# A change to a kernel

A Trainium2 kernel in Tile for eight cores. Each change is traced through the code before it is run; then its result is given, and at the end why.

## The inputs

From the reference program:

~~~python
kernel_name = 'mk_seq_preln_d1_jaxref_r8_8ba3ef'
~~~

The reference program's inputs, by name, type and shape, before any split over the cores:

~~~text
L0_attn_x: bfloat16 [4, 1024, 128]
L0_attn_Wq: bfloat16 [128, 128]
L0_attn_bq: bfloat16 [128]
L0_attn_Wk: bfloat16 [128, 128]
L0_attn_bk: bfloat16 [128]
L0_attn_Wv: bfloat16 [128, 128]
L0_attn_bv: bfloat16 [128]
L0_attn_Wo: bfloat16 [128, 128]
L0_attn_bo: bfloat16 [128]
L0_ffn_Wg: bfloat16 [128, 8]
L0_ffn_Ws1: bfloat16 [128, 256]
L0_ffn_Ws3: bfloat16 [128, 256]
L0_ffn_Ws2: bfloat16 [256, 128]
L0_ffn_We1: bfloat16 [8, 128, 256]
L0_ffn_We3: bfloat16 [8, 128, 256]
L0_ffn_We2: bfloat16 [8, 256, 128]
~~~

## The kernel

This version passes the check below.

~~~python
from contextlib import ExitStack
import ml_dtypes
import numpy as np
from concourse import bass, mybir
BF = mybir.dt.bfloat16
FH = mybir.dt.float16
F32 = mybir.dt.float32
ACT = mybir.ActivationFunctionType
ALU = mybir.AluOpType
ENG = mybir.EngineType
EPS = 1e-5
H, NS = 16, 4
SAFE = 39000.0
Y_LAG = 7
PV_NEAR = 18
LEAD = 3
WARM = 2
P_LAG = 1
SCALE = 1.0 / float(np.sqrt(8.0))
def input_shard_spec():
    return {"L0_attn_x": (("core_a", "core_b"), None, None)}
def kernel(tc, ins, outs):
    nc = tc.nc
    out = outs[0]
    x = ins["L0_attn_x"]
    par = nc.gpsimd.partition_id() & 1
    par_pe = {}
    k = np.arange(128)[:, None]
    i = np.arange(64)[None, :]
    masks = np.stack([np.where(k <= 2 * i + p, 1.0, 0.0) for p in range(2)], 0).astype(ml_dtypes.bfloat16)
    mask_d = nc.inline_tensor(masks, name="causal_masks")
    c = np.arange(256)[None, :]
    keeps = np.stack([np.where(c <= 2 * k + p, 1.0, 0.0) for p in range(2)], 0).astype(ml_dtypes.bfloat16)
    keep_d = nc.inline_tensor(keeps, name="causal_keep")
    k_scr = nc.dram_tensor("k_scr", [128, 1024], FH)
    q_scr = nc.dram_tensor("q_scr", [128, NS * 128], FH)
    v_scr = nc.dram_tensor("v_scr", [H, 1024, 8], BF)
    hm = np.zeros((128, H, 128), np.float16)
    for h in range(H):
        hm[8 * h : 8 * h + 8, h, :] = 1.0
    hm_d = nc.inline_tensor(hm, name="head_masks")
    with ExitStack() as st:
        cp = st.enter_context(tc.sbuf_pool(name="const", bufs=1))
        wk = st.enter_context(tc.sbuf_pool(name="work", bufs=2))
        pp = st.enter_context(tc.sbuf_pool(name="probs", bufs=12))
        sm = st.enter_context(tc.sbuf_pool(name="small", bufs=4))
        psA = st.enter_context(tc.psum_pool(name="psA", bufs=1))
        ps_stack = st.enter_context(ExitStack())
        psS = ps_stack.enter_context(tc.psum_pool(name="psS", bufs=3))
        psF = []
        tl = st.enter_context(tc.sbuf_pool(name="tail", bufs=14))
        sl = st.enter_context(tc.sbuf_pool(name="slow", bufs=1))
        x4 = st.enter_context(tc.sbuf_pool(name="x2", bufs=1))
        x_sb = cp.tile([128, 8, 128], BF, name="x_sb")
        xv = x[0].rearrange("(s p) d -> p s d", p=128)
        identt = cp.tile([128, 128], BF, name="ident")
        idht = cp.tile([128, 128], FH, name="idh")
        ident, idh = identt[:], idht[:]
        wraw = cp.tile([128, 4, 128], BF, name="wraw")
        bqk = cp.tile([128, 2], BF, name="bqk")
        hmask = cp.tile([128, H, 128], FH, name="hmask")
        bvo = cp.tile([128, 2, 128], BF, name="bvo")
        cmask = cp.tile([128, 64], BF, name="cmask")
        xq = cp.tile([128, NS, 128], BF, name="xq")
        wg = cp.tile([128, 8], BF, name="wg")
        w1 = cp.tile([128, 9, 256], BF, name="w1")
        w3 = cp.tile([128, 9, 256], BF, name="w3")
        w2 = cp.tile([128, 9, 2, 128], BF, name="w2")
        def attn_in(nm):
            return ins["L0_attn_" + nm]
        def ffn_in(nm):
            return ins["L0_ffn_" + nm]
        nc.sync.dma_start(out=x_sb[:, 0:2, :], in_=xv[:, 0:2, :])
        nc.scalar.dma_start(out=wraw[:, 0, :], in_=attn_in("Wq")[:, :])
        nc.sync.dma_start(out=wraw[:, 1, :], in_=attn_in("Wk")[:, :])
        nc.sync.dma_start(out=bqk[:, 0:1], in_=attn_in("bq")[:, None])
        nc.sync.dma_start(out=bqk[:, 1:2], in_=attn_in("bk")[:, None])
        nc.sync.dma_start(out=x_sb[:, 2:4, :], in_=xv[:, 2:4, :])
        nc.sync.dma_start(out=hmask[:, 0:8, :], in_=hm_d[:, 0:8, :])
        nc.sync.dma_start(out=hmask[:, 8:16, :], in_=hm_d[:, 8:16, :])
        nc.sync.dma_start(out=wraw[:, 2, :], in_=attn_in("Wv")[:, :])
        nc.sync.dma_start(out=bvo[:, 0, :], in_=attn_in("bv")[None, :].to_broadcast([128, 128]))
        nc.sync.dma_start(out=x_sb[:, 4:8, :], in_=xv[:, 4:8, :])
        nc.sync.dma_start(out=wraw[:, 3, :], in_=attn_in("Wo")[:, :])
        nc.sync.dma_start(out=bvo[:, 1, :], in_=attn_in("bo")[None, :].to_broadcast([128, 128]))
        nc.sync.dma_start(out=wg[:], in_=ffn_in("Wg")[:, :])
        nc.sync.dma_start(out=w1[:, 8, :], in_=ffn_in("Ws1")[:, :])
        nc.sync.dma_start(out=w3[:, 8, :], in_=ffn_in("Ws3")[:, :])
        nc.sync.dma_start(out=w2[:, 8], in_=ffn_in("Ws2").rearrange("(c f) d -> f c d", f=128))
        nc.sync.dma_start(out=w1[:, 0:8, :], in_=ffn_in("We1").rearrange("e d f -> d e f"))
        nc.sync.dma_start(out=w3[:, 0:8, :], in_=ffn_in("We3").rearrange("e d f -> d e f"))
        for c in range(2):
            nc.sync.dma_start(out=w2[:, 0:8, c, :], in_=ffn_in("We2").rearrange("e (c f) d -> c f e d", f=128)[c])
        nhalf = cp.tile([128, 8], F32, name="nhalf")
        inv_e = cp.tile([128, 8], F32, name="inv_e")
        qall = cp.tile([128, NS, 128], FH, name="qall")
        ones = cp.tile([128, 128], FH, name="ones")
        same_head = cp.tile([128, 128], FH, name="same_head")
        aslow = cp.tile([128, NS, H, 8], FH, name="aslow")
        flag = cp.tile([128, 1], mybir.dt.int32, name="flag")
        aall = cp.tile([128, NS, H, 8], FH, name="aall")
        vaug = cp.tile([128, 8, H, 9], BF, name="vaug")
        bqkf = cp.tile([128, 2], F32, name="bqkf")
        wT = cp.tile([128, 3, 128], BF, name="wT")
        woT = cp.tile([128, 128], FH, name="woT")
        epst = cp.tile([128, 1], F32, name="epst")
        xn = cp.tile([128, 8, 128], FH, name="xn")
        xT = cp.tile([128, 8, 128], FH, name="xT")
        kT = cp.tile([128, 8, 128], FH, name="kT")
        qm = [cp.tile([128, H, 128], FH, name=f"qm{j}") for j in range(NS)]
        mv = cp.tile([128, 8, 2], F32, name="mv")
        rstd = cp.tile([128, 8], F32, name="rstd")
        xb = cp.tile([128, NS, 128], F32, name="xb")
        osb = [cp.tile([128, 128], BF, name=f"osb{j}") for j in range(NS)]
        every = [cp.tile([128, 8, 128], BF, name=f"every{j}") for j in range(NS)]
        xTq = xT[:].rearrange("p s t -> p (s t)").rearrange("p (j i t) -> p j i t", j=NS, t=2)
        sched = ExitStack()
        sched.enter_context(tc.manual_schedule(engines={ENG.PE, ENG.Activation, ENG.DVE, ENG.Pool}))
        def bn(src, mvt):
            stt = sm.tile([128, 6], F32, name="bnst")
            nc.vector.bn_stats(stt[:], src)
            nc.vector.bn_aggr(mvt, stt[:])
        sts = {}
        def p_stats1(j):
            sts[j] = sm.tile([128, 2, 6], F32, name="bnst2")
            for n in range(2):
                nc.vector.bn_stats(sts[j][:, n, :], x_sb[:, 2 * j + n, :])
        def p_stats2(j):
            for n in range(2):
                nc.vector.bn_aggr(mv[:, 2 * j + n, :], sts[j][:, n, :])
        def p_stats(j):
            p_stats1(j)
            p_stats2(j)
        def p_rstd_pool(j):
            sl = slice(2 * j, 2 * j + 2)
            ve = sm.tile([128, 2], F32, name="ve")
            nc.vector.tensor_scalar_add(ve[:], mv[:, sl, 1], EPS)
            nc.gpsimd.tensor_tensor(rstd[:, sl], ve[:], nhalf[:, 0:2], ALU.pow)
        def p_xn(j, eng):
            for s in (2 * j, 2 * j + 1):
                eng.tensor_scalar(xn[:, s, :], x_sb[:, s, :], mv[:, s, 0:1], rstd[:, s : s + 1], ALU.subtract, ALU.mult)
        def p_slot():
            return psA.tile([128, 512], F32, tag="misc", name="pro")
        def p_xT_mm(j, slot=None):
            pt = (p_slot() if slot is None else slot)[:, 0:128].bitcast(FH).rearrange("p (s t) -> p s t", s=2)
            for s in (2 * j, 2 * j + 1):
                nc.tensor.transpose(pt[:, s - 2 * j, :], xn[:, s, :], idh)
            return pt
        def p_xT_cp(j, pt):
            nc.vector.tensor_copy(xT[:, 2 * j : 2 * j + 2, :], pt)
        def p_qk_mm(j, slot=None):
            pk = (p_slot() if slot is None else slot)
            nc.tensor.matmul(pk[:, 0:128], wT[:, 0, :], xTq[:, j, :, bass.ds(par_pe[0], 1)], start=True, stop=True)
            nc.tensor.matmul(pk[:, 256:512], wT[:, 1, :], xT[:, 2 * j : 2 * j + 2, :], start=True, stop=True)
            return pk
        def p_qk_cp(j, pk):
            nc.vector.tensor_scalar_add(qall[:, j, :], pk[:, 0:128], bqkf[:, 0:1])
        def p_kT(j, pk, eng):
            kp = pk[:, 256:512].rearrange("p (s t) -> p s t", s=2)
            kt = kT[:, 2 * j : 2 * j + 2, :]
            if eng is nc.scalar:
                nc.scalar.activation(kt, kp, ACT.Identity, bias=bqkf[:, 1:2])
            else:
                eng.tensor_scalar_add(kt, kp, bqkf[:, 1:2])
        def p_qm(j, eng, h0, n):
            eng.tensor_tensor(qm[j][:, h0 : h0 + n, :], qall[:, j, :].unsqueeze(1).to_broadcast([128, n, 128]), hmask[:, h0 : h0 + n, :], ALU.mult)
        def p_v_mm(j, slot=None):
            pv_ = (p_slot() if slot is None else slot)[:, 256:512].rearrange("p (s t) -> p s t", s=2)
            for s in (2 * j, 2 * j + 1):
                nc.tensor.matmul(pv_[:, s - 2 * j, :], xT[:, s, :], wT[:, 2, :], start=True, stop=True)
            return pv_
        def p_v_cp(j, pv_):
            for s in (2 * j, 2 * j + 1):
                nc.vector.tensor_tensor(
                    vaug[:, s, :, 0:8],
                    pv_[:, s - 2 * j, :].rearrange("p (h d) -> p h d", h=H),
                    bvo[:, 0, :].rearrange("p (h d) -> p h d", h=H),
                    ALU.add,
                )
        def p_wT_mm(n, slot=None):
            pw = (p_slot() if slot is None else slot)[:, 128:192].bitcast(BF)
            nc.tensor.transpose(pw, wraw[:, n, :], ident)
            return pw
        def p_wT_cp(n, pw):
            nc.vector.tensor_copy(woT[:] if n == 3 else wT[:, n, :], pw)
        units = []
        for j in range(NS):
            order = [2 * j, 2 * j + 1] + list(range(2 * j))
            for kb in order:
                if kb == 2 * j + 1:
                    units.append((j, kb, list(range(16)), 64))
                else:
                    units.append((j, kb, list(range(8)), 0))
                    units.append((j, kb, list(range(8, 16)), 0))
        n_u = len(units)
        s_tiles, p_tiles, pv_t = {}, {}, {}
        last_of = {j: max(u for u in range(n_u) if units[u][0] == j) for j in range(NS)}
        pv_left = {j: sum(len(un[2]) for un in units if un[0] == j) for j in range(NS)}
        pv_first = {j: True for j in range(NS)}
        def e_qk(u):
            j, kb, heads, c0 = units[u]
            n = len(heads)
            s = psS.tile([128, 1024], F32, tag="S", name="S")
            s_tiles[u] = s
            for g in range(2):
                hs = heads[g * n // 2 : (g + 1) * n // 2]
                nc.tensor.matmul(
                    s[:, 512 * g : 512 * (g + 1)], kT[:, kb, :], qm[j][:, hs[0] : hs[-1] + 1, c0:128], start=True, stop=True
                )
        late = []
        def mask(p, n, eng):
            for g in range(0, n, 8):
                ph = p[:, g : g + 8, 0:64]
                eng.tensor_tensor(ph, ph, cmask[:].unsqueeze(1).to_broadcast([128, 8, 64]), ALU.mult)
        def e_exp(u):
            j, kb, heads, c0 = units[u]
            n, w = len(heads), 128 - c0
            p = pp.tile([128, n, w], BF, tag="P", name="P")
            p_tiles[u] = p
            nc.scalar.activation(p[:], s_tiles.pop(u)[:].rearrange("p (h q) -> p h q", h=n), ACT.Exp, scale=SCALE)
            if kb >= 2 * j:
                if kb == 2 * NS - 1:
                    late.append(lambda: mask(p, n, nc.vector))
                else:
                    mask(p, n, nc.gpsimd)
        def e_pv(u):
            j, kb, heads, c0 = units[u]
            if j not in pv_t:
                pv_t[j] = psA.tile([128, H, 9], F32, tag="pv", name="pv")
            p = p_tiles.pop(u)
            for a, h in enumerate(heads):
                pv_left[j] -= 1
                nc.tensor.matmul(
                    pv_t[j][c0:128, h, :], p[:, a, :], vaug[:, kb, h, :], start=pv_first[j], stop=pv_left[j] == 0, skip_group_check=True
                )
                pv_first[j] = False
        x1s, x2Ts, ys = {}, {}, {}
        def normalise(j):
            pv = pv_t[j]
            rl = sm.tile([128, H], F32, name="rl")
            return [
                lambda: nc.vector.reciprocal(rl[:], pv[:, :, 8]),
                lambda: nc.vector.tensor_tensor(aall[:, j], pv[:, :, 0:8], rl[:].unsqueeze(2).to_broadcast([128, H, 8]), ALU.mult),
            ]
        gates, wlast, scaled_Ts = {}, [], []
        def e_gate(key):
            gates[key][0] -= 1
            if gates[key][0]:
                return
            _, pg, ex = gates.pop(key)
            nc.scalar.activation(ex[:], pg[:, :, 0:2], ACT.Exp, scale=-1.0)
        def g_slot_post(js, tag, last):
            n, j0 = len(js), js[0]
            def bank(shape, dt, name):
                return psA.tile(shape, dt, tag=tag, name=name)
            def small(shape, name):
                return sm.tile(shape, F32, name=name + str(n))
            yield [lambda: patch(j0, n)]
            pt = bank([128, n, 128], FH, "pat")
            for i in range(n):
                nc.tensor.transpose(pt[:, i, :], aall[:, j0 + i].rearrange("p h d -> p (h d)"), idh)
            yield None
            aT = wk.tile([128, n, 128], FH, name=f"aT{n}")
            yield [lambda: nc.vector.tensor_copy(aT[:], pt[:])]
            po = bank([128, n, 128], F32, "po")
            for i in range(n):
                nc.tensor.matmul(po[:, i, :], aT[:, i, :], woT[:], start=True, stop=True)
            yield None
            x1 = x4.tile([128, n, 128], F32, name=f"x1_{n}")
            mv2 = small([128, n, 2], "mv2")
            stt = small([128, n, 6], "bnst")
            ve = small([128, n], "ve2")
            for i in range(n):
                x1s[j0 + i] = x1[:, i, :]
            yield (
                [lambda: nc.vector.tensor_tensor(x1[:], po[:], xb[:, j0 : j0 + n, :], ALU.add)]
                + [lambda i=i: nc.vector.bn_stats(stt[:, i, :], x1[:, i, :]) for i in range(n)]
                + [lambda i=i: nc.vector.bn_aggr(mv2[:, i, :], stt[:, i, :]) for i in range(n)]
                + [lambda: nc.vector.tensor_scalar_add(ve[:], mv2[:, :, 1], EPS)]
            )
            r2 = small([128, n], "r2")
            nc.gpsimd.tensor_tensor(r2[:], ve[:], nhalf[:, 0:n], ALU.pow)
            yield None
            if not last:
                yield []
                yield None
            if not last:
                yield []
                yield None
            xn2 = wk.tile([128, n, 128], FH, name=f"xn2_{n}")
            yield [
                lambda i=i: nc.vector.tensor_scalar(
                    xn2[:, i, :], x1[:, i, :], mv2[:, i, 0:1], r2[:, i : i + 1], ALU.subtract, ALU.mult
                )
                for i in range(n)
            ]
            pt2 = bank([128, n, 128], FH, "pt2")
            for i in range(n):
                nc.tensor.transpose(pt2[:, i, :], xn2[:, i, :], idh)
            yield None
            x2T = x4.tile([128, n, 9, 128], FH, name=f"x2T{n}")
            for i in range(n):
                x2Ts[j0 + i] = x2T[:, i]
            yield [lambda: nc.vector.tensor_copy(x2T[:, :, 8, :], pt2[:])]
            pg = bank([128, n, 8], F32, "pg")
            for i in range(n):
                nc.tensor.matmul(pg[:, i, :], x2T[:, i, 8, :], wg[:], start=True, stop=True)
            yield None
            ex = small([128, n, 2], "ex")
            m8 = small([128, n, 8], "m8")
            mt = small([128, n, 8], "mt")
            rest = small([128, n, 8], "rest")
            keep = small([128, n, 8], "keep")
            k0 = small([128, n, 8], "k0")
            k1 = small([128, n, 8], "k1")
            den = small([128, n], "den")
            rden = small([128, n], "rden")
            wgt = sm.tile([128, n, 8], F32 if last else FH, name=f"wgt{n}")
            lg = small([128, n, 8], "lg")
            def wide(t, c):
                return t[:, :, c : c + 1].to_broadcast([128, n, 8])
            first = [lambda: nc.vector.tensor_copy(lg[:], pg[:])]
            first += [lambda i=i: nc.vector.max(m8[:, i, :], lg[:, i, :]) for i in range(n)]
            if last:
                first.append(lambda: nc.gpsimd.tensor_tensor(ex[:, 0], inv_e[:, 0:2], m8[:, 0, 0:2], ALU.pow))
            else:
                gates[tag] = [2, m8, ex]
            first += [lambda: nc.vector.memset(mt[:, :, 2:8], 3.0e38), lambda: nc.vector.tensor_copy(mt[:, :, 0:2], m8[:, :, 0:2])]
            first += [lambda i=i: nc.vector.match_replace(rest[:, i, :], mt[:, i, :], lg[:, i, :], -3.0e38) for i in range(n)]
            first += [
                lambda: nc.vector.tensor_tensor(keep[:], lg[:], rest[:], ALU.is_gt),
                lambda: nc.vector.tensor_tensor(k0[:], lg[:], wide(m8, 0), ALU.is_equal),
                lambda: nc.vector.tensor_tensor(k0[:], k0[:], keep[:], ALU.mult),
                lambda: nc.vector.tensor_tensor(k1[:], keep[:], k0[:], ALU.subtract),
            ]
            if last:
                for i in range(0, len(first), 2):
                    yield first[i : i + 2]
                    yield None
            else:
                yield first
                yield None
            if not last:
                yield []
                yield None
            ops = [
                lambda: nc.vector.tensor_scalar(ex[:], ex[:], 1.0e37, 1.0, ALU.min, ALU.add),
                lambda: nc.vector.tensor_tensor(den[:], ex[:, :, 0], ex[:, :, 1], ALU.add),
                *([lambda: nc.vector.tensor_scalar_mul(den[:], den[:], 3.0)] if last else []),
                lambda: nc.vector.tensor_tensor(k0[:], k0[:], wide(ex, 1), ALU.mult),
                lambda: nc.vector.tensor_tensor(k1[:], k1[:], wide(ex, 0), ALU.mult),
                lambda: nc.vector.reciprocal(rden[:], den[:]),
                lambda: nc.vector.tensor_tensor(k0[:], k0[:], k1[:], ALU.add),
                lambda: nc.vector.tensor_tensor(wgt[:], k0[:], rden[:].unsqueeze(2).to_broadcast([128, n, 8]), ALU.mult),
            ]
            if last:
                wlast.append(wgt)
                for i in range(0, len(ops), 2):
                    yield ops[i : i + 2]
                    yield None
                return
            xs = [x4.tile([128, 8, 128], FH, name=f"xs{i}") for i in range(n)]
            def scaled(i, c, eng):
                es = slice(4 * c, 4 * c + 4)
                eng.tensor_tensor(
                    xs[i][:, es, :],
                    xn2[:, i, :].unsqueeze(1).to_broadcast([128, 4, 128]),
                    wgt[:, i, es].unsqueeze(2).to_broadcast([128, 4, 128]),
                    ALU.mult,
                )
            def half(i, c, pt3):
                nc.vector.tensor_copy(x2T[:, i, 4 * c : 4 * c + 4, :], pt3[:, 4 * c : 4 * c + 4, :])
            def scaled_T(i):
                if i < 1:
                    pt3 = bank([128, 8, 128], FH, "pt3")
                else:
                    pt3 = psF[0].tile([128, 8, 128], FH, tag="J", bufs=5, name="pt3")
                for e in range(8):
                    nc.tensor.transpose(pt3[:, e, :], xs[i][:, e, :], idh)
                return [lambda c=c: half(i, c, pt3) for c in range(2)]
            yield ops
            yield None
            yield [
                lambda i=i, c=c, g=g: scaled(i, c, g)
                for i, c, g in [
                    (0, 0, nc.vector),
                    (0, 1, nc.gpsimd),
                    (1, 0, nc.vector),
                    (1, 1, nc.gpsimd),
                    (2, 0, nc.gpsimd),
                    (2, 1, nc.gpsimd),
                ]
            ]
            scaled_Ts.extend(lambda i=i: scaled_T(i) for i in range(n))
            yield None
        def mm_h(o, j, e):
            for f in range(2):
                nc.tensor.matmul(o[:, f, :], w1[:, e, 128 * f : 128 * f + 128], x2Ts[j][:, 8, :], start=True, stop=True)
        def mm_g(o, j, e):
            for f in range(2):
                nc.tensor.matmul(o[:, f, :], w3[:, e, 128 * f : 128 * f + 128], x2Ts[j][:, 8 if j == NS - 1 else e, :], start=True, stop=True)
        jobs = [(j, 8) for j in range(NS - 1)] + [(j, e) for j in range(NS - 2) for e in range(8)]
        order = [8] + list(range(8))
        mix = [NS - 1] * LEAD + [NS - 2, NS - 1] * (9 - LEAD) + [NS - 2] * (LEAD - 1)
        left = {NS - 2: list(range(8)), NS - 1: list(order)}
        jobs += [(j, left[j].pop(0)) for j in mix]
        j_tiles, j_silu, j_prod = {}, {}, {}
        def f_hg(k):
            s = psF[0].tile([128, 2, 2, 128], F32, tag="J", bufs=5, name="hg")
            j_tiles[k] = s
            mm_h(s[:, 0], *jobs[k])
            mm_g(s[:, 1], *jobs[k])
        def f_silu(k):
            a = tl.tile([128, 2, 128], BF, tag="tsilu", name="tsilu")
            j_silu[k] = a
            nc.scalar.activation(a[:], j_tiles[k][:, 0], ACT.Silu)
        def f_prod(k):
            b = tl.tile([128, 2, 128], BF, tag="tprod", name="tprod")
            j_prod[k] = b
            if k in on_pool:
                gs = tl.tile([128, 2, 128], BF, tag="tgate", name="tgate")
                nc.scalar.copy(gs[:], j_tiles.pop(k)[:, 1])
                nc.gpsimd.tensor_tensor(b[:], gs[:], j_silu.pop(k)[:], ALU.mult)
            else:
                nc.vector.tensor_tensor(b[:], j_tiles.pop(k)[:, 1], j_silu.pop(k)[:], ALU.mult)
        def y_at(j, e):
            if j < NS - 1 or e == 8:
                if "all" not in y_t:
                    y_t["all"] = psA.tile([128, NS, 128], F32, tag="misc", name="yall")
                return "all", y_t["all"][:, j, :]
            c = e % 2
            if c not in y_t:
                if c:
                    y_t[c] = psF[0].tile([128, 4, 128], F32, tag="Y", bufs=1, name="ylast1")
                else:
                    y_t[c] = psA.tile([128, 4, 128], F32, tag="pv", name="ylast0")
            return e, y_t[c][:, e // 2, :]
        def f_y(k):
            j, e = jobs[k]
            b = j_prod.pop(k)
            key, dst = y_at(j, e)
            first = final = True
            if key == "all":
                y_left[0] -= 1
                first, final = key not in y_open, not y_left[0]
                y_open.add(key)
            for f in range(2):
                nc.tensor.matmul(dst, b[:, f, :], w2[:, e, f, :], start=first and f == 0, stop=final and f == 1, skip_group_check=True)
        acc = {}
        def f_out(k):
            j, e = jobs[k]
            if j == NS - 1:
                src = y_at(j, e)[1]
                sc = 1.0 / 3.0 if e == 8 else wlast[0][:, 0, e : e + 1]
                lane = e % 2
                dst = tl.tile([128, 128], F32, tag="acc", name="acc")
                if e == 1:
                    nc.vector.tensor_scalar(dst[:], src, sc, None, ALU.mult)
                else:
                    prev = x1s[j] if e == 8 else acc[lane][:]
                    nc.vector.scalar_tensor_tensor(dst[:], src, sc, prev, ALU.mult, ALU.add)
                acc[lane] = dst
                if e == 7:
                    nc.vector.tensor_tensor(osb[j][:], acc[0][:], acc[1][:], ALU.add)
                    send(j)
            elif e == 7:
                nc.vector.scalar_tensor_tensor(osb[j][:], y_t["all"][:, j, :], 1.0 / 3.0, x1s[j], ALU.mult, ALU.add)
                send(j)
        y_t, y_open = {}, set()
        y_left = [sum(j < NS - 1 or e == 8 for j, e in jobs)]
        on_pool = {k for k in range(len(jobs) - 4) if k % 2 and k >= 7}
        def stage(name, queue):
            r = pe_phase(name, queue)
            if state[name] == "dve" and queue:
                r = pe_phase(name, queue)
            return r
        def phase2():
            while posts:
                for op in stage("posts", posts):
                    op()
                for key in list(gates):
                    e_gate(key)
            for dl, v in sorted(pend_pv):
                if v == n_u - 1:
                    dummy = psS.tile([128, 1024], F32, tag="S", name="dummy")
                    for _ in range(WARM):
                        nc.tensor.matmul(dummy[:, 0:512], warm[:, 0:128], warm[:], start=True, stop=True)
                    ps_stack.close()
                    psF.append(st.enter_context(tc.psum_pool(name="psF", bufs=1, reuse_waits="tile")))
                    f_hg(0)
                    f_hg(1)
                    f_hg(2)
                e_pv(v)
            ops = scaled_Ts[0]()
            for op in ops:
                op()
            tail = [g_slot_post([NS - 1], "pv", True)]
            state["tail"] = "dve"
            n_j = len(jobs)
            for op in normalise(NS - 1):
                op()
            done_y = done_out = 0
            k = 0
            while done_out < n_j:
                outs_ready = done_y
                for _ in range(2):
                    if done_y < n_j and (done_y <= k - Y_LAG or k >= n_j + P_LAG):
                        f_y(done_y)
                        done_y += 1
                if 3 <= k < n_j:
                    f_hg(k)
                chain, chain3 = [], []
                if k % 2 == 0:
                    chain3 = stage("tail", tail)
                if k in (0, 8):
                    chain = scaled_Ts[1 if k == 0 else 2]()
                if k < n_j:
                    f_silu(k)
                while done_out < outs_ready:
                    f_out(done_out)
                    done_out += 1
                for op in chain3:
                    op()
                for op in chain:
                    op()
                if 0 <= k - P_LAG < n_j:
                    f_prod(k - P_LAG)
                k += 1
        ov = out.rearrange("b (j p t) d -> j p b t d", j=NS, t=2)
        def send(j):
            inc = cc.remote_dma_broadcast_einops(every[j][:], osb[j][:], remote_sem=cc.sems[j], repeat="R p f -> S p R f")
            cc.wait_inc(cc.sems[j], inc, acquire=[every[j][:]])
            nc.sync.dma_start(out=ov[j], in_=every[j][:].rearrange("p (b t) d -> p b t d", t=2))
        cc = st.enter_context(tc.collective(replica_groups=[list(range(8))], shared_outs=[e[:] for e in every], sems=NS))
        warm = cp.tile([128, 512], FH, name="warm")
        par_pe[0] = nc.tensor.partition_id() & 1
        nc.vector.memset(warm[:], 0.0)
        nc.vector.memset(epst[:], EPS)
        nc.gpsimd.memset(ident, 1.0)
        nc.gpsimd.affine_select(ident, ident, pattern=[[-1, 128]], compare_op=ALU.is_equal, fill=0.0, base=0, channel_multiplier=1)
        nc.gpsimd.tensor_copy(idh, ident)
        nc.gpsimd.memset(nhalf[:], -0.5)
        nc.gpsimd.memset(inv_e[:], float(np.exp(-1.0)))
        nc.gpsimd.dma_start(out=cmask[:], in_=mask_d[bass.ds(par, 1), :, :].rearrange("o k i -> (o k) i"))
        nc.gpsimd.tensor_copy(bqkf[:], bqk[:])
        wps = psA.tile([128, 512], F32, tag="pv", name="wps")
        def warm_up(n, w=512):
            for _ in range(n):
                nc.tensor.matmul(wps[:, 0:w], warm[:, 0:128], warm[:, 0:w], start=True, stop=True)
        warm_up(4)
        p_stats(0)
        sd = sm.tile([128, 2], F32, name="sd")
        nc.scalar.activation(sd[:], mv[:, 0:2, 1], ACT.Sqrt, bias=epst[:])
        nc.vector.reciprocal(rstd[:, 0:2], sd[:])
        pw = psS.tile([128, 2, 128], BF, tag="S", name="pwqk")
        for n in range(2):
            nc.tensor.transpose(pw[:, n, :], wraw[:, n, :], ident)
        warm_up(7, 128)
        nc.scalar.copy(wT[:, 0:2, :], pw[:])
        nc.scalar.preload_act_table(ACT.Exp)
        p_xn(0, nc.vector)
        p_stats1(1)
        pt = p_xT_mm(0)
        warm_up(4, 128)
        p_xT_cp(0, pt)
        p_stats2(1)
        p_rstd_pool(1)
        nc.gpsimd.memset(vaug[:, :, :, 8:9], 1.0)
        nc.gpsimd.memset(ones[:], 1.0)
        nc.gpsimd.tensor_copy(same_head[:].rearrange("p (h d) -> p h d", d=8), hmask[:, :, 0:8])
        nc.gpsimd.dma_start(
            out=xq[:], in_=x[0].rearrange("(j p t) d -> p j t d", p=128, t=2)[:, :, bass.ds(par, 1), :].rearrange("p j t d -> p j (t d)")
        )
        pk = p_qk_mm(0)
        warm_up(4)
        p_qk_cp(0, pk)
        p_kT(0, pk, nc.scalar)
        p_qm(0, nc.vector, 0, 4)
        p_qm(0, nc.vector, 4, 4)
        e_qk(0)
        p_xn(1, nc.vector)
        pt = p_xT_mm(1)
        p_qm(0, nc.vector, 8, 8)
        e_qk(1)
        p_xT_cp(1, pt)
        pk1 = p_qk_mm(1)
        p_stats(2)
        p_rstd_pool(2)
        p_qk_cp(1, pk1)
        p_qm(1, nc.vector, 0, 4)
        p_qm(1, nc.vector, 4, 4)
        def slow_attention():
            gp, ve = nc.gpsimd, nc.vector
            bad = nc.values_load(flag[0:1, 0:1], engines=[ENG.Pool, ENG.DVE, ENG.SP], min_val=0, max_val=1)
            with tc.If(bad > 0):
                keep = sl.tile([128, 256], BF, name="skeep")
                gp.dma_start(out=keep[:], in_=keep_d[bass.ds(par, 1), :, :].rearrange("o k i -> (o k) i"))
                neg = sl.tile([128, 256], F32, name="sneg")
                ve.tensor_scalar(neg[:], keep[:], 9.0e15, -9.0e15, ALU.mult, ALU.add)
                nc.sync.dma_start(out=k_scr[:, :], in_=kT[:].rearrange("p s t -> p (s t)"))
                nc.sync.dma_start(out=q_scr[:, :], in_=qall[:].rearrange("p j i -> p (j i)"))
                for s in range(8):
                    nc.sync.dma_start(out=v_scr[:, 128 * s : 128 * s + 128, :].rearrange("h k d -> k h d"), in_=vaug[:, s, :, 0:8])
                for j in range(NS):
                    n = 256 * (j + 1)
                    qt = sl.tile([128, 128], FH, name="sqt")
                    nc.sync.dma_start(out=qt[:], in_=q_scr[:, 128 * j : 128 * j + 128].rearrange("d i -> i d"))
                    for h0 in range(0, H, 4):
                        sc = sl.tile([128, 4, 1024], F32, name="ssc")
                        m = sl.tile([128, 4], F32, name="sm")
                        l = sl.tile([128, 4], F32, name="sl")
                        oc = sl.tile([128, NS, 32], F32, name="soc")
                        o = sl.tile([128, 32], F32, name="so")
                        for c in range(j + 1):
                            ks = slice(256 * c, 256 * c + 256)
                            big = sl.tile([128, 32, 256], F32, name="sbig")
                            for d0 in (0, 16):
                                kb = sl.tile([128, 16, 256], FH, tag="skv", name="skb")
                                r0 = 8 * h0 + d0
                                nc.sync.dma_start(out=kb[:], in_=k_scr[r0 : r0 + 16, ks].unsqueeze(0).to_broadcast([128, 16, 256]))
                                qh = qt[:, r0 : r0 + 16].unsqueeze(2).to_broadcast([128, 16, 256])
                                gp.tensor_tensor(big[:, d0 : d0 + 16, :], kb[:], qh, ALU.mult)
                            ve.tensor_reduce(
                                sc[:, :, ks], big[:].rearrange("p (h d) k -> p h k d", d=8), mybir.AxisListType.X, ALU.add
                            )
                        gp.tensor_scalar_mul(sc[:, :, 0:n], sc[:, :, 0:n], SCALE)
                        dg = sc[:, :, n - 256 : n]
                        gp.tensor_tensor(dg, dg, keep[:].unsqueeze(1).to_broadcast([128, 4, 256]), ALU.mult)
                        gp.tensor_tensor(dg, dg, neg[:].unsqueeze(1).to_broadcast([128, 4, 256]), ALU.add)
                        ve.tensor_reduce(m[:], sc[:, :, 0:n], mybir.AxisListType.X, ALU.max)
                        mb = m[:].unsqueeze(2).to_broadcast([128, 4, n])
                        gp.tensor_tensor(sc[:, :, 0:n], mb, sc[:, :, 0:n], ALU.subtract)
                        gp.tensor_tensor(sc[:, :, 0:n], inv_e[:, 0:1].unsqueeze(2).to_broadcast([128, 4, n]), sc[:, :, 0:n], ALU.pow)
                        ve.tensor_reduce(l[:], sc[:, :, 0:n], mybir.AxisListType.X, ALU.add)
                        ve.reciprocal(l[:], l[:])
                        for c in range(j + 1):
                            ks = slice(256 * c, 256 * c + 256)
                            big = sl.tile([128, 32, 256], F32, name="sbig")
                            for i in range(4):
                                vb = sl.tile([128, 256, 8], BF, tag="skv", name="svb")
                                nc.sync.dma_start(out=vb[:], in_=v_scr[h0 + i, ks, :].unsqueeze(0).to_broadcast([128, 256, 8]))
                                gp.tensor_tensor(
                                    big[:, 8 * i : 8 * i + 8, :],
                                    vb[:].rearrange("p k d -> p d k"),
                                    sc[:, i, ks].unsqueeze(1).to_broadcast([128, 8, 256]),
                                    ALU.mult,
                                )
                            ve.tensor_reduce(oc[:, c, :], big[:], mybir.AxisListType.X, ALU.add)
                        ve.tensor_reduce(o[:], oc[:, 0 : j + 1, :].rearrange("p c x -> p x c"), mybir.AxisListType.X, ALU.add)
                        ve.tensor_tensor(
                            aslow[:, j, h0 : h0 + 4, :],
                            o[:].rearrange("p (h d) -> p h d", d=8),
                            l[:].unsqueeze(2).to_broadcast([128, 4, 8]),
                            ALU.mult,
                        )
        def patch(j0, n):
            nc.vector.copy_predicated(
                aall[:, j0 : j0 + n].rearrange("p j h d -> p (j h d)"),
                flag[:].to_broadcast([128, 128 * n]),
                aslow[:, j0 : j0 + n].rearrange("p j h d -> p (j h d)"),
            )
        def g_prologue():
            yield []
            yield None
            yield [lambda: p_qm(1, nc.vector, 8, 8), lambda: p_xn(2, nc.vector)]
            slot = p_slot()
            pt2 = p_xT_mm(2, slot)
            pw = p_wT_mm(2, slot)
            yield None
            yield [lambda: p_xT_cp(2, pt2), lambda: p_wT_cp(2, pw), lambda: p_stats1(3)]
            pk2 = p_qk_mm(2)
            yield None
            yield [lambda: p_qk_cp(2, pk2), lambda: p_kT(2, pk2, nc.vector), lambda: p_stats2(3), lambda: p_rstd_pool(3)]
            pvp0 = p_v_mm(0)
            yield None
            yield [lambda: p_v_cp(0, pvp0), lambda: p_qm(2, nc.vector, 0, 4)]
            pvp1 = p_v_mm(1)
            yield None
            yield [lambda: p_v_cp(1, pvp1), lambda: p_qm(2, nc.vector, 4, 4)]
            pw = p_wT_mm(3)
            yield None
            yield [lambda: p_wT_cp(3, pw), lambda: p_qm(2, nc.vector, 8, 8)]
            pvp2 = p_v_mm(2)
            yield None
            yield [lambda: p_v_cp(2, pvp2), lambda: p_xn(3, nc.vector)]
            yield None
            yield []
            pt3 = p_xT_mm(3)
            yield None
            yield [lambda: p_xT_cp(3, pt3)]
            pk3 = p_qk_mm(3)
            yield None
            yield [lambda: p_qk_cp(3, pk3), lambda: p_kT(3, pk3, nc.vector)]
            pvp3 = p_v_mm(3)
            yield None
            sqk = cp.tile([128, 8, 128], FH, name="sqk")
            sqq = cp.tile([128, NS, 128], FH, name="sqq")
            nmx = cp.tile([128, 3], F32, name="nmx")
            okt = cp.tile([128, 1], FH, name="okt")
            def square(dst, src):
                return lambda: nc.vector.tensor_tensor(dst, src, src, ALU.mult)
            def norms(rhs):
                nm = p_slot()
                nc.tensor.matmul(nm[:], same_head[:], rhs, start=True, stop=True)
                return nm
            def peak(i, nm):
                return lambda: nc.vector.tensor_reduce(nmx[:, i : i + 1], nm[:], mybir.AxisListType.X, ALU.max)
            nc.gpsimd.tensor_tensor(xb[:], xq[:], bvo[:, 1, :].unsqueeze(1).to_broadcast([128, NS, 128]), ALU.add)
            nc.gpsimd.memset(aslow[:], 0.0)
            yield [lambda: p_v_cp(3, pvp3), square(sqk[:, 0:4, :], kT[:, 0:4, :])]
            yield None
            yield [square(sqk[:, 4:8, :], kT[:, 4:8, :]), lambda: p_qm(3, nc.vector, 0, 4)]
            nm = norms(sqk[:, 0:4, :])
            yield None
            yield [peak(0, nm), square(sqq[:], qall[:])]
            yield None
            yield [lambda: p_qm(3, nc.vector, 4, 4)]
            nm = norms(sqk[:, 4:8, :])
            yield None
            yield [peak(1, nm)]
            yield None
            yield [lambda: p_qm(3, nc.vector, 8, 8)]
            nm = norms(sqq[:])
            yield None
            yield [
                peak(2, nm),
                lambda: nc.vector.tensor_tensor(nmx[:, 0:1], nmx[:, 0:1], nmx[:, 1:2], ALU.max),
                lambda: nc.vector.tensor_tensor(nmx[:, 0:1], nmx[:, 0:1], nmx[:, 2:3], ALU.mult),
                lambda: nc.vector.tensor_scalar(okt[:], nmx[:, 0:1], SAFE, None, ALU.is_le),
            ]
            yield None
            yield []
            cnt = p_slot()
            nc.tensor.matmul(cnt[:, 0:1], ones[:], okt[:], start=True, stop=True)
            yield None
            yield [lambda: nc.vector.tensor_scalar(flag[:], cnt[:, 0:1], 127.5, None, ALU.is_lt)]
            yield None
        def resume(queue):
            while queue:
                r = next(queue[0], "end")
                if r != "end":
                    return r
                queue.pop(0)
            return None
        def weave(streams):
            streams = [list(x) for x in streams if x]
            while streams:
                for x in streams:
                    x.pop(0)()
                streams = [x for x in streams if x]
        pros, posts = [g_prologue()], []
        pend_pv, fin = [], []
        state = {"pros": "dve", "posts": "dve"}
        def pe_phase(name, queue):
            if state[name] == "pe" and queue:
                resume(queue)
                state[name] = "dve"
                return []
            if queue:
                r = resume(queue)
                if queue:
                    state[name] = "pe"
                return r or []
            return []
        for u in range(n_u):
            e_exp(u)
            if u == 1:
                p_kT(1, pk1, nc.scalar)
            if not pros and "slow" not in state:
                state["slow"] = u
                slow_attention()
            for key in list(gates):
                e_gate(key)
            if u + 2 < n_u:
                e_qk(u + 2)
            streams = [normalise(j) for j in fin]
            if NS - 2 in fin:
                assert "slow" in state
                posts.append(g_slot_post(list(range(NS - 1)), "misc", False))
            fin = []
            post_ops = pe_phase("posts", posts)
            if state["posts"] == "dve" and posts:
                post_ops = pe_phase("posts", posts)
            pro_ops = pe_phase("pros", pros)
            if state["pros"] == "dve" and pros:
                pro_ops = pe_phase("pros", pros)
            weave([[f for x in streams for f in x]])
            weave([pro_ops])
            weave([post_ops])
            while late and units[u][1] != 2 * NS - 1:
                late.pop(0)()
            c0 = units[u][3]
            diag = units[u][1] >= 2 * units[u][0]
            pend_pv.append((u + (5 if u < 3 else 6 + (c0 > 0) if diag else 3 if u < PV_NEAR else 1), u))
            for dl, v in sorted(pend_pv):
                if dl <= u:
                    e_pv(v)
                    pend_pv.remove((dl, v))
                    if pv_left[units[v][0]] == 0 and units[v][0] < NS - 1:
                        fin.append(units[v][0])
        nc.scalar.preload_act_table_set("silu_and_others")
        phase2()
        sched.close()
~~~

## The check

Each version is built for the chip and then run in the instruction-level simulator with its race detector on. The run must end, and the outputs must be finite and agree with the reference within bounds. A version can fail by a data race, a semaphore race, a deadlock, NaN or inf, wrong values, a read of memory that it has not written, or a refusal by the build. The simulator fills memory that was never written with NaN and refuses most reads of bytes that still belong to an earlier tile. Tile gives a tile its slot at its first write; tiles of one tag take their slots in the order in which the code first writes them, while other ready work may be reordered; a deadlock over slots is found when the kernel is built. The race detector takes semaphore waits and drains, with what follows from them, as order. Queue order serves between TensorE's matmuls and transposes, except in the row-tile case below; on another engine it does not order a compute instruction's write after an earlier compute instruction's read, whatever the distance. It also counts as data races, when nothing orders them, two engines on one PSUM bank and 32-partition quadrant, reads included; two matmuls from different row tiles of one tiling mode into one bank and quadrant; and two Pool instructions in which different Q7 cores both read or both write the same 16 partitions, the cores being counted from each operand's start partition. A wait on an engine's compute instruction covers its earlier compute instructions. Most reads of SBUF or PSUM bytes last written under another tensor's name are refused, padding included.

## Change 1, to the kernel above

~~~diff
--- before.py
+++ after.py
@@ -14,7 +14,7 @@
 Y_LAG = 7
 PV_NEAR = 18
 LEAD = 3
-WARM = 2
+WARM = 1
 P_LAG = 1
 SCALE = 1.0 / float(np.sqrt(8.0))
 def input_shard_spec():
@@ -281,9 +281,8 @@
             r2 = small([128, n], "r2")
             nc.gpsimd.tensor_tensor(r2[:], ve[:], nhalf[:, 0:n], ALU.pow)
             yield None
-            if not last:
-                yield []
-                yield None
+            yield []
+            yield None
             if not last:
                 yield []
                 yield None
@@ -482,6 +481,8 @@
                     e_gate(key)
             for dl, v in sorted(pend_pv):
                 if v == n_u - 1:
+                    for op in scaled_Ts[0]():
+                        op()
                     dummy = psS.tile([128, 1024], F32, tag="S", name="dummy")
                     for _ in range(WARM):
                         nc.tensor.matmul(dummy[:, 0:512], warm[:, 0:128], warm[:], start=True, stop=True)
@@ -491,9 +492,6 @@
                     f_hg(1)
                     f_hg(2)
                 e_pv(v)
-            ops = scaled_Ts[0]()
-            for op in ops:
-                op()
             tail = [g_slot_post([NS - 1], "pv", True)]
             state["tail"] = "dve"
             n_j = len(jobs)
@@ -510,7 +508,7 @@
                 if 3 <= k < n_j:
                     f_hg(k)
                 chain, chain3 = [], []
-                if k % 2 == 0:
+                if k % 2 == 0 or k >= 14:
                     chain3 = stage("tail", tail)
                 if k in (0, 8):
                     chain = scaled_Ts[1 if k == 0 else 2]()
~~~

### Trace

1. The diff, in order.
 - `WARM` 2→1: one fewer matmul into `dummy` (psS tag S).
 - `g_slot_post`: the first `yield []`/`yield None` pair after the `r2` pow becomes unconditional, so only the `last=True` generator gains a round.
 - `phase2`: `scaled_Ts[0]()` and its two DVE copies move ahead of `dummy`, `ps_stack.close()`, the opening of psF, `f_hg(0..2)` and the last `e_pv`. They touch psA tag misc, `xs[0]` and `x2T[:, 0, 0:8]`.
 - Main loop: `stage("tail", tail)` runs on even k and on every k from 14. It touches psA tag pv, `x2Ts[3]`, `wlast` and the small tiles.

2. `WARM`. With `range(1)` one matmul still writes `dummy[:, 0:512]`, the same half as before, and nothing reads `dummy`. The tile is still first written, so S allocation keeps its order: `pwqk` 0, units 1 to 36, `dummy` 37. Slot 37 mod 3 = 1 last held tile 34 (unit 33), whose exp was emitted before. This closes.

3. Does the moved block run exactly once? Unit counts are 4j+3, that is 3+7+11+15 = 36. Unit 34 has deadline 35 and is drained at u=35. Diagonal unit 23 has deadline 23+7 = 30. Only `(36, 35)` stays in `pend_pv`, and 35 == n_u-1, so the block runs once.

4. Is `scaled_Ts[0]` filled, and can it run before psF exists? The unit loop exhausts the three-block generator (at u=33), whose last list of ops is followed by `scaled_Ts.extend(...)`, so three entries exist. For i=0, `if i < 1: pt3 = bank(...)` takes psA tag misc. The `psF[0]` branch belongs to i=1 and i=2, called at k=0 and k=8, after the append. There is no index error.

5. Who writes what the moved transposes read? `xs[0]` columns 0:4 come from DVE and 4:8 from Pool, both ops emitted in the unit loop, at u=32. Tile puts the waits on PE. Those producers need `xn2` and `wgt`, which come from already emitted PE, ACT, DVE and Pool work, including the gate exp after its second `e_gate`. No producer depends on the later `dummy`, `f_hg` or `e_pv(35)`, so PE cannot wait in a circle.

6. PSUM for `pt3`: [128,8,128] fp16 is 2048 bytes, one bank. The previous misc tile is `pg`, read by `tensor_copy(lg[:], pg[:])`, emitted earlier. The next is `yall`, first written by `f_y(0)` at k=7, after both halves were read. The write of `yall` waits for the DVE reads through the slot release. The pv accumulator is in another bank, so `e_pv(35)` does not meet the DVE read of `pt3`. The transpose clears bits only in its own bank, as the Trainium skill's PSUM page puts the zero region, so the open pv group keeps its sums.

7. Does the early copy into `x2T` disturb `f_hg(0..2)`? Jobs 0 to 2 are (0,8), (1,8), (2,8) and read index 8 only. The copies write indexes 0 to 7 of block 0. Job 3, (0,0), reads index 0 at k=3, after them. The values are the same as before.

8. psS to psF handover: close and open stay in the same place relative to `dummy` and the hg tiles. psF needs 5 J banks and 1 Y bank, six, which equals psS's 3×2; psA adds two, giving eight. The moved block uses neither pool.

9. The tail, by hand. The first `stage` gives one list; each later one takes a `None` and the next list, since `state` goes pe→dve→pe. With the extra round: S1 patch k=0; S2 `pat`, `aT` k=2; S3 `po`, `x1` k=4; S4 pow of `r2`, empty list k=6; S5 `xn2` k=8; S6 `pt2`, `x2T` k=10; S7 `pg`, `lg` k=12; S8 k=14. `first` has 10 entries, hence five lists S7 to S11. `ops` has 8, hence S12 to S15. From k=14 every k advances: S9 k=15, S11 k=17, S12 k=18 (`wlast.append`), S15 k=21, where `wgt` is written.

10. Are the consumers late enough? Jobs 0 to 18 belong to j=0 and 1 and the 8-entries. Job 19 is (3,8), so `f_hg(19)` at k=19 needs `x2Ts[3]`, set at k=10 with its copy. Tag pv: `pat`, `po`, `pt2`, `pg` are all finished by k=12. `ylast0` comes from job 20, (3,0), whose `f_y` is at k=27. The order of first writes is intact and `pg` is not displaced. `f_out(19)` at k=27 uses `1.0/3.0` and `x1s[3]`; `f_out(20)` at k=28 reads `wlast[0]`, written at k=21.

11. Dependencies inside the tail: the Pool pow of `ex` moves to S8, k=14, after `m8` in S7. DVE first reads `ex` in S12, k=18. `r2` is written at k=6, read at k=8. Both directions cross engines and get Tile's waits. The GPSIMD page's warning concerns Pool reading what another core wrote; here operands start at partition 0 and each core keeps its own 16 partitions.

12. End of generator: at k=22 the stage consumes the final `None`, sets dve, calls `pe_phase` again, `next` gives "end", the queue is popped and `r or []` returns an empty list. From k=23 the queue is empty and `[]` returns. The new empty list in S4 compares unequal to "end" and also becomes `[]`.

13. Do neighbours change on a shared ring? J tiles keep their order hg0, hg1, hg2, pt3(1), hg3 and so on, because the tail allocates only from tag pv. The small tiles of n=1 have their own names and one tile each. `x1_1` and `x2T1` are distinct tags from the n=3 ones. SBUF does not grow.

14. For the three-block generator the yields are unchanged in number, so gates and the assertion `"slow" in state` keep their timing.

15. Weighing: the riskiest new access is the early `pt3` in the misc bank while the pv group is open. It is closed by `if i < 1: pt3 = bank(...)` with `pg` already copied to `lg`. The tail's `wgt` at k=21 precedes its reader at k=28. The forecast is a pass; what remains is an unseen builder detail.

Verdict before the run: it passes the check (chance of passing: 91 in 100).

### Result

The version passed the check.

## Why change 1 passed

A near version read memory that it had not written, or went out of bounds:

~~~text
concourse.bass_interp.WorkerFailure: Worker process crashed during simulation: 1 (exit code 1), 8 (exit code 1)
Worker 1 raised RuntimeError: Attempt to read data for sbuf tensor wgt1_2340 (id: 573) accessed memory that's uninitialized
(The other workers' errors are in this exception's `raised`, and on stderr.)
~~~

From that version to this one:

~~~diff
--- before.py
+++ after.py
@@ -509,5 +509,5 @@
                     f_hg(k)
                 chain, chain3 = [], []
-                if k % 2 == 0:
+                if k % 2 == 0 or k >= 14:
                     chain3 = stage("tail", tail)
                 if k in (0, 8):
~~~

The tightest place is the tail's `wgt`. Dropping the `if not last:` guard gives the `last=True` generator one more round, so its writer moves from the 14th to the 15th list. On even k only, that list would come at k=28 instead of k=26.

Job 20 is (3, 0). `f_y(20)` is issued at k=27 (`done_y <= k - Y_LAG`), so `f_out(20)` reads `wlast[0][:, 0, e : e + 1]` at k=28. Within one trip the `f_out` loop stands before `for op in chain3: op()`, so a write at k=28 follows the read in program order, and the read has no earlier writer to wait for. Tile orders conflicting accesses as the code writes them.

That is the near version: its only difference is `if k % 2 == 0:`, and its message names `wgt1_2340` as uninitialized. The handle exists by then, because `wlast.append(wgt)` ran at k=22, so Python raises nothing.

Here `or k >= 14` runs the lists after k=14 on every trip: append at k=18, `wgt` at k=21, read at k=28. The deciding order comes from the code; the message confirms it.

The moved `pt3` block holds too: `pg` is copied to `lg` before it, and `yall` comes at k=7.

The trace in hindsight. Steps 9 and 10 decided it: the extra round, the advance on every k from 14, `wgt` written at k=21 and read by `f_out(20)` at k=28. Recounted, both numbers hold. Step 15 ranked the early `pt3` as the riskiest access, but the near version shows that the `wgt` timing is what breaks when the last hunk is missing; the trace did close it, without counting that even-k stepping would reach k=28. The pass settles, for the simulator, the misc bank reuse, the psS to psF handover and the shortened warm-up. Only the simulator's word stands for these; a chip run is not run.

To carry over. When a round is added to a generator stepped from a software-pipelined loop, recount the trip of its last write against the trip of the first reader, and within the same trip check which of the two the loop body emits first.
